# A change to a kernel

A Trainium2 kernel in raw Bass. Each change is traced through the code before it is run; then its result is given, and at the end why.

## The inputs

From the reference program:

~~~python
kernel_name = 'mk_adaln_d1_jaxref_r8_a5ae19'
~~~

The reference program's inputs, by name, type and shape:

~~~text
L0_attn_x: float32 [2, 1024, 128]
L0_attn_in_proj_f: float32 [512, 128]
L0_attn_conv_w_f: float32 [256, 4]
L0_attn_conv_b_f: float32 [256]
L0_attn_x_proj_f: float32 [96, 256]
L0_attn_dt_w_f: float32 [256, 64]
L0_attn_dt_b_f: float32 [256]
L0_attn_A_log_f: float32 [256, 16]
L0_attn_D_f: float32 [256]
L0_attn_out_proj_f: float32 [128, 256]
L0_attn_in_proj_b: float32 [512, 128]
L0_attn_conv_w_b: float32 [256, 4]
L0_attn_conv_b_b: float32 [256]
L0_attn_x_proj_b: float32 [96, 256]
L0_attn_dt_w_b: float32 [256, 64]
L0_attn_dt_b_b: float32 [256]
L0_attn_A_log_b: float32 [256, 16]
L0_attn_D_b: float32 [256]
L0_attn_out_proj_b: float32 [128, 256]
L0_attn_ln_w: float32 [128]
L0_attn_ln_b: float32 [128]
L0_ffn_Wg: float32 [8, 128]
L0_ffn_W1: float32 [8, 128, 512]
L0_ffn_b1: float32 [8, 512]
L0_ffn_W2: float32 [8, 512, 128]
L0_ffn_b2: float32 [8, 128]
L0_c: float32 [2, 128]
L0_wmod: float32 [128, 768]
~~~

## The kernel

This version passes the check below. Parts that the changes do not touch are left out, as marked.

~~~python
import numpy as np
import concourse.bass as bass
from concourse import mybir
from contextlib import ExitStack
NB, L, D = 2, 1024, 128
DI, DS, DC, DR = 256, 16, 4, 64
E, TOPK, F = 8, 64, 512
P = 128
NH = DI // P
NBLK = L // P
CH = 512
NCH = L // CH
BPC = CH // P
XD = DR + 2 * DS
NU = 2 * NB
NG = NU * DS
NT = NG * NH
PAD = DC - 1
FC = F // P
NPAIR = E // 2
EPS = 1e-5
NBIAS = 2 * NH
WPARTS = [("a_log", 2 * NH * DS), ("dskip", 2 * NH),
          ("in_x", 2 * DI), ("in_z", 2 * DI), ("xproj", 2 * NH * XD), ("outproj", 2 * NH * D),
          ("wg", E), ("b1", E * FC), ("b2", E), ("bias", 2 * NBIAS)]
WAT, WCOLS = {}, 0
# ... lines 27 to 29 left out
CONVW_COLS = 2 * DC * DI
DVE_BLOCKS, DVE_BLOCKS_SOFTPLUS, DVE_BLOCKS_LAST = 3, 4, 2
SP_FROM, SP_TO = 9, 13
def dve_blocks(g):
    u, s = divmod(g, DS)
    if u + 1 == NU:
        return DVE_BLOCKS_LAST
    return DVE_BLOCKS_SOFTPLUS if SP_FROM <= s < SP_TO else DVE_BLOCKS
FIRST_ITEMS = ([("X", 0), ("X", 2), ("X", 1), ("X", 3), ("B", 0), ("B", 1), ("BT", 0)]
               + [("DT", j) for j in range(4)] + [("DU", j) for j in range(4)])
LAST_ITEMS = [("YT", j) for j in range(4)] + [("O", j) for j in range(2)]
NORM_ITEMS = [("LT", 0), ("LT", 1), ("LG", 0), ("ST", 0), ("ST", 1), ("PT", 0)]
NORM_AT = {8: 0, 9: 1, 11: 2, 12: 3, 13: 4, 14: 5, 15: 6, 30: 7}
POW_AT = (9, 15)
NORM_ITEM_AT = {("LT", 0): 0, ("LT", 1): 1, ("LG", 0): 3, ("ST", 0): 7, ("ST", 1): 8, ("PT", 0): 31}
SOFTMAX_AT, CHOOSE_AT, SLOTS_AT = 6, 10, 28
CHOOSE_STEPS = [t for t in range(CHOOSE_AT, SLOTS_AT) if t % 9 != 0]
assert len(CHOOSE_STEPS) == 2 * (TOPK // 8)
def parts_of(kind):
    return 4 if kind == "X" else 2
def schedule():
    parts = [[] for _ in range(NT)]
    for u in range(NU):
        items = []
        if u + 1 < NU:
            items += [("X", 0, u + 1)]
            items += [(k, j, u - 1) for k, j in LAST_ITEMS] if u > 0 else [("Z", j, u) for j in range(4)]
            items += [("X", j, u + 1) for j in range(1, 4)]
            items += [("B", 0, u + 1), ("B", 1, u + 1), ("BT", 0, u + 1)]
            items += [("DT", j, u + 1) for j in range(4)] + [("Z", j, u + 1) for j in range(4)]
            items += [("DU", j, u + 1) for j in range(4)]
        at = NH * DS * u
        for it in items:
            for p in range(0, parts_of(it[0]), 2):
                parts[at] += [(it, p), (it, p + 1)]
                at += 1
        assert at <= NH * DS * (u + 1) - 2
    at = NH * DS * (NU - 1)
    for (k, j), t in NORM_ITEM_AT.items():
        parts[at + t] += [((k, j, 0), 0), ((k, j, 0), 1)]
    for k, j in LAST_ITEMS:
        t = min(t for t in range(3, NH * DS) if not parts[at + t])
        parts[at + t] += [((k, j, NU - 2), 0), ((k, j, NU - 2), 1)]
    ends = [[it for it, p in row if p == parts_of(it[0]) - 1] for row in parts]
    return parts, [row[0] if row else None for row in ends]
PARTS, ENDS = schedule()
LN_AT = 22
ORDER = [(k, j, 0) for k, j in FIRST_ITEMS]
ORDER += [it for it in ENDS if it is not None]
NLAST = len(ORDER)
ORDER += [(k, j, NU - 1) for k, j in LAST_ITEMS] + [(k, j, 1) for k, j in NORM_ITEMS]
NUMBER = {it: n for n, it in enumerate(ORDER)}
NFIRST = len(FIRST_ITEMS)
BY_ACT = ("B", "DU", "YT", "LT")
BY_DVE = ("X", "Z", "BT", "DT", "O", "LG", "ST", "PT")
def count_of(it, kinds):
    return sum(o[0] in kinds for o in ORDER[:NUMBER[it] + 1])
def finish_at(e):
    u, t = divmod(e, DS * NH)
    if u + 1 == NU or t not in (LN_AT + 1, LN_AT + 2):
        return ()
    return (0, 1) if t == LN_AT + 1 else (2, 3)
def build_block(nc, x_d, mod_d, wpack_d, bcast_d, dtw_d, w1_d, w2_d, crow_d, out_d):
    fp32 = mybir.dt.float32
    ALU = mybir.AluOpType
    ACT = mybir.ActivationFunctionType
    AX = mybir.AxisListType
    ctx = ExitStack()
    with ctx:
        def sb(name, shape):
            return ctx.enter_context(nc.sbuf_tensor(name, shape, fp32))
        def pb(name, shape):
            return ctx.enter_context(nc.psum_tensor(name, shape, fp32))
        def sem(name):
            return ctx.enter_context(nc.semaphore(name))
        x = sb("x", [P, NB, NBLK, D])
        acc = sb("acc", [P, NB, NBLK, D])
        hT = sb("hT", [P, NB, L + 2 * PAD])
        wp = sb("wp", [P, WCOLS])
        bias3 = ctx.enter_context(nc.sbuf_tensor("bias3", [3, 2, NH, P], mybir.dt.bfloat16))
        ones3 = ctx.enter_context(nc.sbuf_tensor("ones3", [3, 1], mybir.dt.bfloat16))
        part16 = ctx.enter_context(nc.sbuf_tensor("part16", [P, 2, NBIAS], mybir.dt.bfloat16))
        part32 = sb("part32", [P, NBIAS, 3])
        lnv = sb("lnv", [P, 2, D])
        dtw = sb("dtw", [DR, 2, DI])
        area1 = sb("area1", [P, 2, 2, NH, L])
        xc = [area1[:, p, 0] for p in range(2)]
        delta = [area1[:, p, 1] for p in range(2)]
        area2 = sb("area2", [P, 2, 2, NBLK, DI])
        duT = [area2[:, p, 0] for p in range(2)]
        gz = [area2[:, p, 1] for p in range(2)]
        bT = sb("bT", [P, 2, NBLK, DS])
        sp_e = sb("sp_e", [P, NH * NCH, CH])
        xdbl = sb("xdbl", [XD, L])
        th = sb("th", [P, CH])
        dA = sb("dA", [P, 3, L])
        dBuT = sb("dBuT", [P, 2, NBLK, DI])
        hc = sb("hc", [P, 3, L])
        area3 = sb("area3", [P, 6 + NH, L])
        hs = area3[:, 0:3, :]
        Cb = area3[:, 3:6, :]
        yg = area3[:, 6:6 + NH, :]
        sp_w = yg.rearrange("p h (c n) -> p (h c) n", c=NCH)
        wtap = sb("wtap", [P, 2, DC, DI])
        Aneg = sb("Aneg", [P, 2, NH, DS])
        dskip = sb("dskip", [P, 2, NH, P])
        ident = sb("ident", [P, P])
        ones = sb("ones", [1, P])
        scT = sb("scT", [P, 4, NB])
        modT = sb("modT", [P, 6, NB])
        g0 = sb("g0", [P, NB, D])
        g1 = sb("g1", [P, NB, D])
        b2g = sb("b2g", [P, NB, E])
        st = sb("st", [P, NB * NBLK, 6])
        mv = sb("mv", [P, NB * NBLK, 2])
        rstd = sb("rstd", [P, NB * NBLK])
        mhalf = sb("mhalf", [P, NB * NBLK])
        yT = pb("yT", [P, NH, NBLK, P])
        dBu = [pb(f"dBu{i}", [P, CH]) for i in range(3)]
        pro = pb("pro", [P, CH])
        def bank(it):
            n = NUMBER[it]
            if n >= NLAST:
                return [pro, dBu[1]][(n - NLAST) % 2]
            if n < NFIRST:
                return [pro, yT[:, 0, 0:BPC], yT[:, 0, BPC:NBLK], yT[:, 1, 0:BPC], yT[:, 1, BPC:NBLK]][n % 5]
            return pro
        def flat(b):
            return b[:, :] if len(b.shape) == 2 else b.rearrange("p n t -> p (n t)")
        def th_of(it):
            return th[:, :] if NUMBER[it] >= NFIRST else hs[:, 0, (NUMBER[it] % 2) * CH:(NUMBER[it] % 2 + 1) * CH]
        s_x = sem("x_loaded")
        s_w = sem("weights_loaded")
        s_m = sem("modulation_loaded")
        s_v = sem("ln_and_dt_weights_loaded")
        s_c = sem("consts_ready")
        xvar_ready = sem("xvar_ready")
        xrstd_ready = sem("xrstd_ready")
        tanhc_ready = sem("tanhc_ready")
        aexp_ready = sem("aexp_ready")
        siluc_ready = sem("siluc_ready")
        mod_ready = sem("mod_ready")
        gab_ready = sem("gab_ready")
        modt_ready = sem("modt_ready")
        xn_ready = sem("xn_ready")
        xn_turned = sem("xn_turned")
        ht_ready = sem("ht_ready")
        parts_ready = sem("bias_parts_ready")
        parts_turned = sem("bias_parts_turned")
        weights_ready = sem("weights_ready")
        bias_ready = sem("bias_ready")
        gab_kept = sem("gab_kept")
        pro_ready = sem("pro_ready")
        item_act = sem("item_act")
        item_dve = sem("item_dve")
        tanh_ready = sem("tanh_ready")
        ln_ready = sem("ln_ready")
        e_ready = sem("e_ready")
        w_ready = sem("w_ready")
        r_ready = sem("r_ready")
        delta_ready = sem("delta_ready")
        du_ready = sem("du_ready")
        c_stored = sem("c_stored")
        cb_ready = [sem(f"cb_ready{i}") for i in range(3)]
        da_ready = sem("da_ready")
        dbut_act = sem("dbut_act")
        dbut_dve = sem("dbut_dve")
        dbu_ready = sem("dbu_ready")
        scan_done = sem("scan_done")
        hc_done = sem("hc_done")
        yacc_done = sem("yacc_done")
        gate_done = sem("gate_done")
        act_step = sem("act_step")
        dve_step = sem("dve_step")
        var_ready = sem("var_ready")
        rstd_ready = sem("rstd_ready")
        lnx_ready = sem("lnx_ready")
        exp_ready = sem("exp_ready")
        sm_ready = sem("sm_ready")
        ones_ready = sem("ones_ready")
        pos_ready = sem("pos_ready")
        onehot_ready = sem("onehot_ready")
        gathered = sem("gathered")
        ext_ready = sem("ext_ready")
        slogits_ready = sem("slogits_ready")
        slots_shifted = sem("slots_shifted")
        slots_exp = sem("slots_exp")
        eot_ready = sem("eot_ready")
        eo_turned = sem("eo_turned")
        gcol_ready = sem("gcol_ready")
        up_ready = sem("up_ready")
        gelu_ready = sem("gelu_ready")
        turned = sem("onehot_turned")
        kept_act = sem("onehot_kept_act")
        kept_dve = sem("onehot_kept_dve")
        down_ready = sem("down_ready")
        eo_ready = sem("eo_ready")
        scattered = sem("scattered")
        x2_ready = sem("x2_ready")
        s_w1 = sem("w1_loaded")
        s_w2 = sem("w2_loaded")
        s_out = sem("out_stored")
        def w(name, n=None):
            return wp[:, WAT[name]:WAT[name] + (dict(WPARTS)[name] if n is None else n)]
        def down_bank(q):
            return dBu[0] if q % 2 == 0 else dBu[2]
        def up_bank(q):
            return flat(yT[:, 0, q % 2 * BPC:(q % 2 + 1) * BPC])
        def dtb(dr, half):
            at = WAT["bias"] + NBIAS + dr * NH + half
            return wp[:, at:at + 1]
        def unit(u):
            return u // 2, u % 2, u % 2
        def wait_item(eng, *it):
            if it[0] in BY_ACT:
                eng.wait_ge(item_act, count_of(it, BY_ACT))
            else:
                eng.wait_ge(item_dve, count_of(it, BY_DVE))
        def chunks(u):
            return range(NCH) if u % 2 == 0 else range(NCH - 1, -1, -1)
        def dt_count(j, u):
            return 4 * u + j + 1
        inx = w("in_x").rearrange("p (d c) -> p d c", d=2)
        wz = w("in_z").rearrange("p (d c) -> p d c", d=2)
# ... lines 254 to 280 left out
        eo = area3[:, 3, :].rearrange("p (b q h) -> p b q h", b=NB, q=NPAIR)
        lnx = sp_e[:, :, :].rearrange("p (b m) (n d) -> p b (m n) d", b=NB, n=BPC)
        eoT = hc[:, 0, 0:CH].rearrange("p (e k) -> p e k", e=E)
        slg = hc[:, 0, CH:CH + NB * NPAIR * E].rearrange("p (b q e) -> p b q e", b=NB, q=NPAIR)
# ... lines 285 to 297 left out
        def _(sp):
            def load_x(b):
                sp.dma_start(x[:, b], x_d[b].rearrange("(n p) d -> p n d", p=P)).then_inc(s_x, 16)
# ... lines 301 to 309 left out
            for g in range(NG):
                u, s = divmod(g, DS)
                if s == 0:
                    wait_item(sp, "B", 1, u)
                    sp.dma_start(crow_d[u], xdbl[DR + DS:XD, :]).then_inc(c_stored, 16)
                    sp.wait_ge(c_stored, 16 * (u + 1))
                if g >= 3:
                    sp.wait_ge(hc_done, NH * (g - 2))
                if g == NG - DS // 2:
                    wait_item(sp, "X", 3, NU - 1)
                    sp.wait_ge(var_ready, 2)
                    wait_item(sp, "LG", 0, 0)
                    for dst, lo, hi in ((w2a, 0, 4), (w2b, 4, 6), (w2c, 6, 8)):
                        sp.dma_start(dst, w2_d[lo:hi].rearrange("e (c p) h -> p e c h", p=P)).then_inc(s_w2, 16)
                sp.dma_start(Cb[:, g % 3, :], crow_d[u, s:s + 1, :].partition_broadcast(P)).then_inc(cb_ready[g % 3], 16)
            sp.wait_ge(dbu_ready, NCH * NT)
            sp.dma_start(w1s, w1_d.rearrange("e h f -> h e f")).then_inc(s_w1, 16)
            for b in range(NB):
                for c in range(NCH):
                    ns = slice(c * BPC, (c + 1) * BPC)
                    sp.wait_ge(x2_ready, NCH * b + c + 1)
                    sp.dma_start(out_d[b].rearrange("(n p) d -> p n d", p=P)[:, ns, :], x[:, b, ns, :]).then_inc(s_out, 16)
            sp.wait_ge(s_out, 16 * NB * NCH)
        @block.gpsimd
        def _(g_):
            g_.memset(ident[:, :], 0.0).then_inc(s_c, 1)
            g_.memset(ones[:, :], 1.0).then_inc(s_c, 1)
            g_.memset(mhalf[:, :], -0.5).then_inc(s_c, 1)
            g_.memset(ones3[:, :], 1.0).then_inc(s_c, 1)
            g_.memset(hT[:, :, :], 0.0).then_inc(s_c, 1)
            g_.memset(emask[:, :, :], 0.0).then_inc(s_c, 1)
            g_.iota(iotak[:, :], [[1, TOPK]], base=1, channel_multiplier=0,
                    allow_small_or_imprecise_dtypes=True).then_inc(s_c, 1)
            g_.wait_ge(s_c, 7)
            g_.affine_select(out=ident[:, :], in_=ident[:, :], compare_op=ALU.not_equal, fill=1.0, base=0,
                             pattern=[[-1, P]], channel_multiplier=1).then_inc(s_c, 1)
            g_.wait_ge(s_c, 8)
            g_.affine_select(out=emask[0:64, :, :], in_=emask[0:64, :, :], compare_op=ALU.not_equal, fill=1.0,
                             base=0, pattern=[[-2, NPAIR], [1, E]], channel_multiplier=0).then_inc(s_c, 1)
            g_.wait_ge(s_c, 9)
            g_.affine_select(out=emask[64:P, :, :], in_=emask[64:P, :, :], compare_op=ALU.not_equal, fill=1.0,
                             base=-1, pattern=[[-2, NPAIR], [1, E]], channel_multiplier=0).then_inc(s_c, 1)
            g_.wait_ge(s_c, 10)
            for b in range(NB):
                rs = slice(b * NBLK, (b + 1) * NBLK)
                g_.wait_ge(xvar_ready, b + 1)
                g_.tensor_tensor(rstd[:, rs], rstd[:, rs], mhalf[:, rs], ALU.pow).then_inc(xrstd_ready, 1)
            def pool_r(j, u):
                g_.wait_ge(w_ready, dt_count(j, u))
                g_.tensor_tensor(sp_w[:, j, :], sp_e[:, j, :], sp_w[:, j, :], ALU.subtract).then_inc(r_ready, 1)
            def pool_du(j, u):
                _, _, par = unit(u)
                half, c = divmod(j, NCH)
                g_.wait_ge(delta_ready, dt_count(j, u))
                g_.tensor_tensor(sp_w[:, j, :], delta[par][:, half, c * CH:(c + 1) * CH],
                                 xc[par][:, half, c * CH:(c + 1) * CH], ALU.mult).then_inc(du_ready, 1)
            pows = [0]
            def rstd_pow(b):
                pows[0] += 1
                g_.wait_ge(var_ready, pows[0])
                rs = slice(b * NBLK, (b + 1) * NBLK)
                g_.tensor_tensor(rstd[:, rs], rstd[:, rs], mhalf[:, rs], ALU.pow).then_inc(rstd_ready, 1)
            for j in range(4):
                pool_r(j, 0)
            for j in range(4):
                pool_du(j, 0)
            for e in range(NT):
                g = e // NH
                for j in finish_at(e):
                    pool_du(j, e // (DS * NH) + 1)
                g_.wait_ge(scan_done, NCH * (e + 1))
                g_.wait_ge(cb_ready[g % 3], 16 * (g // 3 + 1))
                if e >= 3:
                    g_.wait_ge(yacc_done, e - 2)
                g_.tensor_tensor(hc[:, e % 3, :], hs[:, e % 3, :], Cb[:, g % 3, :], ALU.mult).then_inc(hc_done, 1)
                if e >= 1 and ENDS[e - 1] is not None and ENDS[e - 1][0] == "DT":
                    pool_r(*ENDS[e - 1][1:])
                if e - NH * DS * (NU - 2) in POW_AT:
                    rstd_pow(0)
                if e == NH * DS * (NU - 1) + 2:
                    g_.memset(onesr[0], 1.0).then_inc(ones_ready, 1)
            g_.memset(onesr[1], 1.0).then_inc(ones_ready, 1)
            for n in range(2):
                rstd_pow(1)
        @block.scalar
        def _(act):
            cnt = [0]
            def then_wait(ins):
                cnt[0] += 1
                ins.then_inc(act_step, 1)
                act.wait_ge(act_step, cnt[0])
            act.wait_ge(s_m, 16)
            nc.scalar.activation(scT[:, 0, :], cT, ACT.Tanh, scale=0.5).then_inc(tanhc_ready, 1)
            act.wait_ge(s_w, 32)
            nc.scalar.activation(Aneg[:, :, :, :].rearrange("p a b c -> p (a b c)"), w("a_log"),
                                 ACT.Exp).then_inc(aexp_ready, 1)
            act.wait_ge(modt_ready, 1)
            act.wait_ge(s_c, 10)
            def modulate(b):
                act.wait_ge(xn_turned, b + 1)
                for c in range(NCH):
                    src = yT[:, 0, c * BPC:(c + 1) * BPC].rearrange("p n t -> p (n t)") if b == 0 else dBu[1 + c][:, :]
                    last = nc.scalar.activation(hT[:, b, PAD + c * CH:PAD + (c + 1) * CH], src, ACT.Identity,
                                                bias=modT[:, 0, b:b + 1], scale=modT[:, 1, b:b + 1])
                last.then_inc(ht_ready, 1)
            modulate(0)
            def item_a(kind, j, u):
                b, dr, par = unit(u)
                it = (kind, j, u)
                src = flat(bank(it))
                half, c = divmod(j, NCH)
                if kind not in ("BT", "O", "LG", "ST", "PT"):
                    act.wait_ge(pro_ready, NUMBER[it] + 1)
                if kind in ("X", "Z"):
                    if it in ORDER[2:NFIRST]:
                        wait_item(act, *ORDER[NUMBER[it] - 2])
                    nc.scalar.activation(th_of(it), src, ACT.Tanh).then_inc(tanh_ready, 1)
                elif kind == "B":
                    if u > 0:
                        act.wait_ge(c_stored, 16 * u)
                    nc.scalar.activation(xdbl[:, j * CH:(j + 1) * CH], src[0:XD, :], ACT.Copy).then_inc(item_act, 1)
                elif kind == "DT":
                    then_wait(nc.scalar.activation(sp_e[:, j, :], src, ACT.Abs, bias=dtb(dr, half)))
                    nc.scalar.activation(sp_e[:, j, :], sp_e[:, j, :], ACT.Exp, scale=-1.0).then_inc(e_ready, 1)
                elif kind == "DU":
                    nc.scalar.activation(duT[par][:, c * BPC:(c + 1) * BPC, half * P:(half + 1) * P],
# ... lines 436 to 441 left out
            def logs(u):
                for j in range(NH * NCH):
                    act.wait_ge(r_ready, dt_count(j, u))
                    nc.scalar.activation(sp_e[:, j, :], sp_e[:, j, :], ACT.Ln, bias=1.0).then_inc(ln_ready, 1)
            def exp_tile(e):
                u, s, half = e // (DS * NH), e // NH % DS, e % NH
                _, dr, par = unit(u)
                if s == 0:
                    act.wait_ge(delta_ready, dt_count(NCH * half + NCH - 1, u))
                if e >= 3:
                    act.wait_ge(scan_done, NCH * (e - 2))
                nc.scalar.activation(dA[:, e % 3, :], delta[par][:, half, :], ACT.Exp,
                                     scale=Aneg[:, dr, half, s:s + 1]).then_inc(da_ready, 1)
            def scale_block(g, n):
                u, s = divmod(g, DS)
                _, _, par = unit(u)
                return nc.scalar.activation(dBuT[:, g % 2, n, :], duT[par][:, n, :], ACT.Copy,
                                            scale=bT[:, par, n, s:s + 1])
            def scale_blocks(g, ns):
                u = g // DS
                if g % DS == 0:
                    wait_item(act, "DU", 3, u)
                    wait_item(act, "BT", 0, u)
                if g >= 2:
                    act.wait_ge(dbu_ready, NCH * NH * (g - 1))
                for n in ns:
                    last = scale_block(g, n)
                if n == NBLK - dve_blocks(g) - 1:
                    last.then_inc(dbut_act, 1)
            def logits_exp(b):
                wait_item(act, "LG", 0, b)
                rs = slice(b * NBLK, (b + 1) * NBLK)
                nc.scalar.activation(lg[:, rs, :], lg[:, rs, :], ACT.Exp).then_inc(exp_ready, 1)
# ... lines 475 to 482 left out
            for e in range(NT):
                g, half = divmod(e, NH)
                if e + 1 < NT:
                    exp_tile(e + 1)
                if g + 1 < NG:
                    na = NBLK - dve_blocks(g + 1)
                    scale_blocks(g + 1, range(na // 2) if half == 0 else range(na // 2, na))
                if e and ENDS[e - 1] is not None:
                    item_a(*ENDS[e - 1])
                if e % (DS * NH) == LN_AT and g // DS + 1 < NU:
                    logs(g // DS + 1)
                if e == NH * DS * (NU - 1) + SOFTMAX_AT - 1:
                    logits_exp(0)
            for k, j in LAST_ITEMS:
                item_a(k, j, NU - 1)
            def gathered_tokens(b):
                act.wait_ge(gathered, b + 1)
                nc.scalar.activation(exT[:, b, :], dBu[0][:, :], ACT.Identity,
                                     bias=modT[:, 3, b:b + 1], scale=modT[:, 4, b:b + 1]).then_inc(ext_ready, 1)
            def slots_softmax(b):
                act.wait_ge(slots_shifted, b + 1)
                nc.scalar.activation(slg[:, b], slg[:, b], ACT.Exp).then_inc(slots_exp, 1)
            def keep_turned(b, m):
                q, c = divmod(m, NCH)
                act.wait_ge(turned, b * 2 * NPAIR + m + 1)
                nc.scalar.activation(onehotT[:, b, q, c * BPC:(c + 1) * BPC, :], yT[:, 1, c * BPC:(c + 1) * BPC],
                                     ACT.Copy).then_inc(kept_act, 1)
            def keep_down(b, q):
                act.wait_ge(down_ready, b * NPAIR + q + 1)
                for e in (2 * q, 2 * q + 1):
                    last = nc.scalar.activation(eoT[:, e, :], down_bank(q)[:, e % 2 * TOPK:(e % 2 + 1) * TOPK], ACT.Identity,
                                                bias=b2g[:, b, e:e + 1], scale=modT[:, 5, b:b + 1])
                last.then_inc(eot_ready, 1)
            def hidden(b, q):
                act.wait_ge(up_ready, b * NPAIR + q + 1)
                if q >= 2:
                    act.wait_ge(down_ready, b * NPAIR + q - 1)
                for i in range(2):
                    for c in range(FC):
                        at = (i * FC + c) * TOPK
                        last = nc.scalar.activation(hid[:, q % 2, i, c, :], up_bank(q)[:, at:at + TOPK],
                                                    ACT.Gelu_apprx_tanh, bias=b1c[:, 2 * q + i, c:c + 1])
                last.then_inc(gelu_ready, 1)
            gathered_tokens(0)
            slots_softmax(0)
            def keep_eo(b, q):
                act.wait_ge(gcol_ready, 1)
                act.wait_ge(eo_turned, b * NPAIR + q + 1)
                nc.scalar.activation(eo[:, b, q, :], down_bank(q)[:, P:2 * P], ACT.Copy,
                                     scale=gcol[:, b, q:q + 1]).then_inc(eo_ready, 1)
# ... lines 533 to 554 left out
        def _(dve):
            cnt = [0]
            def step(ins):
                cnt[0] += 1
                ins.then_inc(dve_step, 1)
                dve.wait_ge(dve_step, cnt[0])
            def x_stats(b):
                rows = range(b * NBLK, (b + 1) * NBLK)
                rs = slice(b * NBLK, (b + 1) * NBLK)
                dve.wait_ge(s_x, 16 * (b + 1))
                for n in rows:
                    last = nc.vector.bn_stats(st[:, n, :], x[:, b, n % NBLK, :])
                step(last)
                for n in rows:
                    last = nc.vector.bn_aggr(mv[:, n, :], st[:, n, :])
                step(last)
                nc.vector.tensor_scalar(rstd[:, rs], mv[:, rs, 1], EPS, None, ALU.add).then_inc(xvar_ready, 1)
            def x_norm(b):
                dve.wait_ge(xrstd_ready, b + 1)
                for n in range(NBLK):
                    r = b * NBLK + n
                    last = nc.vector.tensor_scalar(acc[:, b, n, :], x[:, b, n, :], mv[:, r, 0:1], rstd[:, r:r + 1],
                                                   ALU.subtract, ALU.mult)
                last.then_inc(xn_ready, 1)
# ... lines 579 to 581 left out
            step(nc.vector.tensor_scalar(scT[:, 1, :], cT, 0.5, None, ALU.mult))
            step(nc.vector.scalar_tensor_tensor(scT[:, 2, :], scT[:, 0, :], 1.0, scT[:, 1, :], ALU.add, ALU.mult))
            for b in range(NB):
                last = nc.vector.tensor_copy(scB[:, b, :], scT[:, 2, b:b + 1].to_broadcast([P, P]))
# ... lines 586 to 597 left out
            step(nc.vector.tensor_copy(modT[:, :, :], pro[:, 0:6 * NB].rearrange("p (j b) -> p j b", j=6)))
            nc.vector.tensor_scalar(modT[:, 1, :], modT[:, 1, :], 1.0, None, ALU.add)
            nc.vector.tensor_scalar(modT[:, 4, :], modT[:, 4, :], 1.0, None, ALU.add).then_inc(modt_ready, 1)
            for dr in range(2):
                for k in range(DC):
# ... lines 603 to 608 left out
            def other_weights():
                nc.vector.tensor_scalar(wz, wz, 0.5, None, ALU.mult)
                dve.wait_ge(aexp_ready, 1)
                nc.vector.tensor_scalar(Aneg[:, :, :, :], Aneg[:, :, :, :], -1.0, None, ALU.mult)
                dve.wait_ge(s_c, 10)
                for dr in range(2):
                    for half in range(NH):
                        at = WAT["dskip"] + dr * NH + half
                        last = nc.vector.tensor_scalar(dskip[:, dr, half, :], ident[:, :], wp[:, at:at + 1], None, ALU.mult)
                last.then_inc(weights_ready, 1)
            def clamp_gate(out, g, sign, size):
                step(nc.vector.tensor_scalar(sign, g, 0.0, 2.0, ALU.is_ge, ALU.mult))
                step(nc.vector.scalar_tensor_tensor(size, g, -1.0, g, ALU.mult, ALU.max))
                step(nc.vector.tensor_scalar(size, size, 0.25, None, ALU.max))
                step(nc.vector.scalar_tensor_tensor(out, sign, -1.0, size, ALU.add, ALU.mult))
            def gates():
                dve.wait_ge(gab_ready, 1)
                step(nc.vector.tensor_copy(gtemp[:, 0, :], dBu[0][:, 0:NB * D]))
                clamp_gate(gtemp[:, 0, :], gtemp[:, 0, :], gtemp[:, 1, :], gtemp[:, 2, :])
                dve.wait_ge(s_v, 32)
                for b in range(NB):
                    ga = gtemp[:, 0, b * D:(b + 1) * D]
                    nc.vector.tensor_tensor(g1[:, b, :], ga, lnw, ALU.mult)
                    step(nc.vector.tensor_tensor(g0[:, b, :], ga, lnb, ALU.mult))
                clamp_gate(modT[:, 5, :], modT[:, 5, :], scT[:, 0, :], scT[:, 1, :])
                for b in range(NB):
                    last = nc.vector.tensor_scalar(b2g[:, b, :], w("b2"), modT[:, 5, b:b + 1], None, ALU.mult)
                last.then_inc(gab_kept, 1)
            def add_ln_b():
                for b in range(NB):
                    step(nc.vector.tensor_tensor(x[:, b], x[:, b], g0[:, b:b + 1, :].to_broadcast([P, NBLK, D]), ALU.add))
            def item_v(kind, j, u):
                b, dr, par = unit(u)
                it = (kind, j, u)
                src = flat(bank(it))
                half, c = divmod(j, NCH)
                if kind == "X":
                    dve.wait_ge(tanh_ready, count_of(it, ("X", "Z")))
                    nc.vector.scalar_tensor_tensor(xc[par][:, half, c * CH:(c + 1) * CH], th_of(it), 1.0, src,
                                                   ALU.add, ALU.mult).then_inc(item_dve, 1)
                elif kind == "Z":
                    dve.wait_ge(tanh_ready, count_of(it, ("X", "Z")))
                    nc.vector.scalar_tensor_tensor(gz[par][:, 2 * j:2 * j + 2, :].rearrange("p n d -> p (n d)"),
                                                   th_of(it), 1.0, src, ALU.add, ALU.mult).then_inc(item_dve, 1)
                elif kind == "BT":
                    dve.wait_ge(pro_ready, NUMBER[it] + 1)
                    nc.vector.tensor_copy(bT[:, par, :, :],
                                          src[:, 0:NBLK * 2 * DS].rearrange("p (n s) -> p n s", n=NBLK)[:, :, 0:DS]
                                          ).then_inc(item_dve, 1)
                elif kind == "DT":
                    out = delta[par][:, half, c * CH:(c + 1) * CH]
                    dve.wait_ge(e_ready, dt_count(j, u))
                    nc.vector.tensor_scalar(sp_w[:, j, :], sp_e[:, j, :], 1.0, -1.0, ALU.add, ALU.add).then_inc(w_ready, 1)
                    nc.vector.tensor_scalar(out, src, dtb(dr, half), 0.0, ALU.add, ALU.max).then_inc(item_dve, 1)
                elif kind == "LG":
                    rs = slice(u * NBLK, (u + 1) * NBLK)
                    logits = src[:, 0:NBLK * E].rearrange("p (r e) -> p r e", e=E)
                    dve.wait_ge(pro_ready, NUMBER[it] + 1)
                    step(nc.vector.tensor_reduce(lmax[:, rs], logits, AX.X, ALU.max))
                    nc.vector.tensor_tensor(lg[:, rs, :], logits, lmax[:, rs].unsqueeze(2).to_broadcast([P, NBLK, E]),
                                            ALU.subtract).then_inc(item_dve, 1)
                elif kind == "ST":
                    dve.wait_ge(pro_ready, NUMBER[it] + 1)
                    nc.vector.tensor_copy(smT[:, j * CH:(j + 1) * CH], src[0:E, :]).then_inc(item_dve, 1)
                elif kind == "PT":
                    dve.wait_ge(pro_ready, NUMBER[it] + 1)
                    nc.vector.tensor_copy(posT[:, u].rearrange("p n e -> p (n e)"), src[:, 0:NBLK * E]).then_inc(item_dve, 1)
                elif kind == "O":
                    dst = acc[:, b, j * BPC:(j + 1) * BPC, :].rearrange("p n d -> p (n d)")
                    dve.wait_ge(pro_ready, NUMBER[it] + 1)
                    if dr == 0:
                        nc.vector.tensor_copy(dst, src).then_inc(item_dve, 1)
                    else:
                        nc.vector.tensor_tensor(dst, src, dst, ALU.add).then_inc(item_dve, 1)
            def norm_stage(b, stage):
                rows = range(b * NBLK, (b + 1) * NBLK)
                rs = slice(b * NBLK, (b + 1) * NBLK)
                src = acc if stage < 5 else x
                if stage == 0:
                    wait_item(dve, "O", 1, 2 * b + 1)
                if stage in (0, 5):
                    for n in rows:
                        last = nc.vector.bn_stats(st[:, n, :], src[:, b, n % NBLK, :])
                    step(last)
                elif stage in (1, 6):
                    for n in rows:
                        last = nc.vector.bn_aggr(mv[:, n, :], st[:, n, :])
                    step(last)
                    nc.vector.tensor_scalar(rstd[:, rs], mv[:, rs, 1], EPS, None, ALU.add).then_inc(var_ready, 1)
                elif stage in (2, 7):
                    dve.wait_ge(rstd_ready, 2 * b + (1 if stage == 2 else 2))
                    dst = acc if stage == 2 else lnx
                    for r in rows:
                        last = nc.vector.tensor_scalar(dst[:, b, r % NBLK, :], src[:, b, r % NBLK, :], mv[:, r, 0:1],
                                                       rstd[:, r:r + 1], ALU.subtract, ALU.mult)
                    if stage == 2:
                        step(last)
                    else:
                        last.then_inc(lnx_ready, 1)
                elif stage == 3:
                    step(nc.vector.tensor_tensor(acc[:, b], acc[:, b], g1[:, b:b + 1, :].to_broadcast([P, NBLK, D]),
                                                 ALU.mult))
                elif stage == 4:
                    step(nc.vector.tensor_tensor(x[:, b], x[:, b], acc[:, b], ALU.add))
            def finish_delta(j, u):
                _, _, par = unit(u)
                half, c = divmod(j, NCH)
                out = delta[par][:, half, c * CH:(c + 1) * CH]
                wait_item(dve, "DT", j, u)
                dve.wait_ge(ln_ready, dt_count(j, u))
                step(nc.vector.tensor_tensor(sp_e[:, j, :], sp_e[:, j, :], sp_w[:, j, :], ALU.add))
                nc.vector.tensor_tensor(out, out, sp_e[:, j, :], ALU.add).then_inc(delta_ready, 1)
            def scale_blocks(g):
                u, s = divmod(g, DS)
                _, _, par = unit(u)
                if s == 0:
                    wait_item(dve, "DU", 3, u)
                    wait_item(dve, "BT", 0, u)
                if g >= 2:
                    dve.wait_ge(dbu_ready, NCH * NH * (g - 1))
                for n in range(NBLK - dve_blocks(g), NBLK):
                    last = nc.vector.tensor_scalar(dBuT[:, g % 2, n, :], duT[par][:, n, :],
                                                   bT[:, par, n, s:s + 1], None, ALU.mult)
                last.then_inc(dbut_dve, 1)
            def scan_chunk(e, i):
                u, q = e // (DS * NH), NCH * e + i
                c = chunks(u)[i]
                if i == 0:
                    dve.wait_ge(da_ready, e + 1)
                    if e >= 3:
                        dve.wait_ge(hc_done, e - 2)
                dve.wait_ge(dbu_ready, q + 1)
                if i:
                    dve.wait_ge(scan_done, q)
                lo, hi = c * CH, (c + 1) * CH
                if u % 2 == 0:
                    init = hs[:, e % 3, lo - 1:lo] if i else 0.0
                    nc.vector.tensor_tensor_scan(hs[:, e % 3, lo:hi], dA[:, e % 3, lo:hi], dBu[q % 3][:, :],
                                                 init, ALU.mult, ALU.add).then_inc(scan_done, 1)
                else:
                    init = hs[:, e % 3, hi:hi + 1] if i else 0.0
                    nc.vector.tensor_tensor_scan(hs[:, e % 3, lo:hi][:, ::-1], dA[:, e % 3, lo:hi][:, ::-1],
                                                 dBu[q % 3][:, ::-1], init, ALU.mult, ALU.add).then_inc(scan_done, 1)
            def gate(u, half):
                _, _, par = unit(u)
                dve.wait_ge(yacc_done, NH * DS * (u + 1) - (NH - 1 - half))
                wait_item(dve, "Z", 3, u)
                at = gz[par][:, :, half * P:(half + 1) * P]
                nc.vector.tensor_tensor(at, yT[:, half], at, ALU.mult).then_inc(gate_done, 1)
            def softmax(b):
                rs = slice(b * NBLK, (b + 1) * NBLK)
                dve.wait_ge(exp_ready, b + 1)
                step(nc.vector.tensor_reduce(lsum[:, rs], lg[:, rs, :], AX.X, ALU.add))
                step(nc.vector.reciprocal(lsum[:, rs], lsum[:, rs]))
                nc.vector.tensor_tensor(sm[:, b], lg[:, rs, :], lsum[:, rs].unsqueeze(2).to_broadcast([P, NBLK, E]),
                                        ALU.mult).then_inc(sm_ready, 1)
            def choose(b, k):
                r, marking = divmod(k, 2)
                src = smT if r == 0 else smW[b]
                if k == 0:
                    wait_item(dve, "ST", 1, b)
                if not marking:
                    step(nc.vector.max(top8[:, r, :], src))
                else:
                    step(nc.vector.match_replace(smW[b], top8[:, r, :], src, -1.0))
            def slots(b, stage):
                if stage == 0:
                    step(nc.vector.tensor_scalar(smT, smW[b], 0.0, None, ALU.is_lt))
                elif stage == 1:
                    dve.wait_ge(ones_ready, b + 1)
                    step(nc.vector.tensor_tensor_scan(smW[b], onesr[b], smT, 0.0, ALU.mult, ALU.add))
                else:
                    nc.vector.tensor_tensor(smW[b], smW[b], smT, ALU.mult).then_inc(pos_ready, 1)
            def build_onehot(b, ns):
                wait_item(dve, "PT", 0, b)
                for n in ns:
                    nc.vector.tensor_tensor(onehot[:, b, n, :].rearrange("p (e k) -> p e k", e=E),
                                            posT[:, b, n, :].unsqueeze(2).to_broadcast([P, E, TOPK]),
                                            iotak[:, :].unsqueeze(1).to_broadcast([P, E, TOPK]),
                                            ALU.is_equal).then_inc(onehot_ready, 1)
            def slots_shift(b):
                slogits = dBu[0][:, 0:NPAIR * E].rearrange("p (q e) -> p q e", e=E)
                dve.wait_ge(slogits_ready, b + 1)
                step(nc.vector.tensor_reduce(smax[:, b], slogits, AX.X, ALU.max))
                nc.vector.tensor_tensor(slg[:, b], slogits, smax[:, b].unsqueeze(2).to_broadcast([P, NPAIR, E]),
                                        ALU.subtract).then_inc(slots_shifted, 1)
            def slots_weights(b):
                dve.wait_ge(slots_exp, b + 1)
                step(nc.vector.tensor_reduce(smax[:, b], slg[:, b], AX.X, ALU.add))
                step(nc.vector.reciprocal(smax[:, b], smax[:, b]))
                step(nc.vector.tensor_tensor(gtmp[:, b], slg[:, b], emask[:, :, :], ALU.mult))
                step(nc.vector.tensor_reduce(gcol[:, b], gtmp[:, b], AX.X, ALU.add))
                ins = nc.vector.tensor_tensor(gcol[:, b], gcol[:, b], smax[:, b], ALU.mult)
                if b == 0:
                    ins.then_inc(gcol_ready, 1)
                else:
                    step(ins)
            def add_experts(b):
                for c in range(NCH):
                    dve.wait_ge(scattered, NCH * b + c + 1)
                    ns = slice(c * BPC, (c + 1) * BPC)
                    nc.vector.tensor_tensor(x[:, b, ns, :], yT[:, 0, ns, :], x[:, b, ns, :], ALU.add).then_inc(x2_ready, 1)
            for k, j in FIRST_ITEMS:
                if (k, j) == ("DU", 0):
# ... lines 813 to 825 left out
            for e in range(NT):
                g, half = divmod(e, NH)
                u, s = divmod(g, DS)
                scan_chunk(e, 0)
                if u > 0 and e % (NH * DS) in (1, 2):
                    gate(u - 1, e % (NH * DS) - 1)
                for j in finish_at(e):
                    finish_delta(j, u + 1)
                if e and ENDS[e - 1] is not None:
                    item_v(*ENDS[e - 1])
                scan_chunk(e, 1)
                if half == 0 and g + 1 < NG:
                    scale_blocks(g + 1)
                if e - NH * DS * (NU - 2) in NORM_AT:
                    norm_stage(0, NORM_AT[e - NH * DS * (NU - 2)])
                if u == NU - 1:
                    t = e % (NH * DS)
                    if t == SOFTMAX_AT:
# ... lines 844 to 849 left out
            build_onehot(0, range(0, 6))
            gate(NU - 1, 0)
            gate(NU - 1, 1)
            build_onehot(0, range(6, NBLK))
            for k, j in LAST_ITEMS:
                item_v(k, j, NU - 1)
            for stage in range(8):
                if stage == 2:
# ... lines 858 to 874 left out
            def keep_down(b, q):
                dve.wait_ge(down_ready, b * NPAIR + q + 1)
                for e in (2 * q, 2 * q + 1):
                    last = nc.vector.tensor_scalar(eoT[:, e, :], down_bank(q)[:, e % 2 * TOPK:(e % 2 + 1) * TOPK], modT[:, 5, b:b + 1],
                                                   b2g[:, b, e:e + 1], ALU.mult, ALU.add)
                last.then_inc(eot_ready, 1)
            def keep_eo(b, q):
                dve.wait_ge(eo_turned, b * NPAIR + q + 1)
                nc.vector.tensor_scalar(eo[:, b, q, :], down_bank(q)[:, P:2 * P], gcol[:, b, q:q + 1], None,
                                        ALU.mult).then_inc(eo_ready, 1)
# ... lines 885 to 896 left out
        def _(pe):
            def mm(out, lhsT, rhs, start, stop):
                return nc.tensor.matmul(out, lhsT, rhs, start=start, stop=stop, skip_group_check=True)
            def turn(out, in_, start, idn=None):
                return nc.tensor.matmul(out, in_, ident[:, :] if idn is None else idn, start=start, stop=True,
                                        is_transpose=True, skip_group_check=True)
            pe.wait_ge(s_c, 10)
# ... lines 904 to 907 left out
            def turn_xn(b):
                pe.wait_ge(xn_ready, b + 1)
                for n in range(NBLK):
                    dst = yT[:, 0, n, :] if b == 0 else dBu[1 + n // BPC][:, n % BPC * P:(n % BPC + 1) * P]
                    last = turn(dst, acc[:, b, n, :], True)
                last.then_inc(xn_turned, 1)
# ... lines 914 to 925 left out
            def item_t(it, part):
                kind, j, u = it
                b, dr, par = unit(u)
                n_it = NUMBER[it]
                dst = flat(bank(it))
                half, c = divmod(j, NCH)
                if part == 0 and n_it >= 5:
                    wait_item(pe, *ORDER[n_it - (5 if n_it < NFIRST else 1 if n_it < NLAST + 1 else 2)])
# ... lines 934 to 960 left out
                elif kind == "DU":
                    if part == 0:
                        pe.wait_ge(du_ready, dt_count(j, u))
                    for i in (2 * part, 2 * part + 1):
                        last = turn(dst[:, i * P:(i + 1) * P], sp_w[:, j, i * P:(i + 1) * P], True)
                elif kind == "YT":
                    if part == 0:
# ... lines 968 to 1001 left out
                if part == parts_of(kind) - 1:
                    last.then_inc(pro_ready, 1)
            def dbu_chunk(e, i):
                u, half = e // (DS * NH), e % NH
# ... lines 1006 to 1016 left out
            def y_start(u, half):
                _, dr, par = unit(u)
                if u > 0:
                    pe.wait_ge(gate_done, NH * (u - 1) + half + 1)
                for n in range(NBLK):
                    mm(yT[:, half, n, :], xc[par][:, half, n * P:(n + 1) * P], dskip[:, dr, half, :],
                       n % BPC == 0, True)
            def y_add(e):
                half = e % NH
                pe.wait_ge(hc_done, e + 1)
                for n in range(NBLK):
                    last = turn(yT[:, half, n, :], hc[:, e % 3, n * P:(n + 1) * P], False)
                last.then_inc(yacc_done, 1)
# ... lines 1030 to 1041 left out
            for e in range(NT):
                u, t = divmod(e, DS * NH)
                for i in range(NCH):
                    if e + 1 < NT:
# ... lines 1046 to 1052 left out
            def gather(b, ns):
                for n in ns:
                    pe.wait_ge(onehot_ready, b * NBLK + n + 1)
                    last = mm(dBu[0][:, :], lnx[:, b, n, :], onehot[:, b, n, :], n == 0, n == NBLK - 1)
                if n == NBLK - 1:
                    last.then_inc(gathered, 1)
            def slot_logits(b):
                pe.wait_ge(ext_ready, b + 1)
                for q in range(NPAIR):
                    last = mm(dBu[0][:, q * E:(q + 1) * E], exT[:, b, q * P:(q + 1) * P], w("wg"), True, True)
                last.then_inc(slogits_ready, 1)
            def up(b, q):
                if q >= 2:
                    pe.wait_ge(gelu_ready, b * NPAIR + q - 1)
                for i in range(2):
                    for c in range(FC):
                        at = (i * FC + c) * TOPK
                        e = 2 * q + i
                        last = mm(up_bank(q)[:, at:at + TOPK], w1s[:, e, c * P:(c + 1) * P],
                                  exT[:, b, e * TOPK:(e + 1) * TOPK], True, True)
                last.then_inc(up_ready, 1)
            def down(b, q):
                pe.wait_ge(gelu_ready, b * NPAIR + q + 1)
                if q == 0:
                    pe.wait_ge(slots_shifted, b + 1)
                if q >= 2:
                    pe.wait_ge(eo_ready, b * NPAIR + q - 1)
                for i in range(2):
                    e = 2 * q + i
                    for c in range(FC):
                        last = mm(down_bank(q)[:, e % 2 * TOPK:(e % 2 + 1) * TOPK], w2s[e][:, c, :], hid[:, q % 2, i, c, :],
                                  c == 0, c == FC - 1)
                last.then_inc(down_ready, 1)
            def turn_onehot(b, m):
                q, c = divmod(m, NCH)
                if b == 0 and m >= 2:
                    pe.wait_ge(kept_act, m - 1)
                elif b == 1 and m < 2:
                    pe.wait_ge(kept_act, 2 * NPAIR)
                elif b == 1:
                    pe.wait_ge(kept_dve if c else kept_act, (0 if c else 2 * NPAIR) + m // 2)
                for n in range(c * BPC, (c + 1) * BPC):
                    last = turn(yT[:, 1, n, :], onehot[:, b, n, q * P:(q + 1) * P], True)
                last.then_inc(turned, 1)
            def turn_eo(b, q):
                pe.wait_ge(eot_ready, b * NPAIR + q + 1)
                last = turn(down_bank(q)[:, P:2 * P], eoT[:, 2 * q:2 * q + 2, :].rearrange("p e k -> p (e k)"), True)
                last.then_inc(eo_turned, 1)
# ... lines 1101 to 1120 left out
            def norm_items(items):
                for k, j in items:
                    for part in range(parts_of(k)):
                        item_t((k, j, 1), part)
# ... lines 1125 to 1143 left out
            for k, j in LAST_ITEMS:
                for part in range(parts_of(k)):
                    item_t((k, j, NU - 1), part)
            gather(0, range(4, NBLK))
            slot_logits(0)
# ... lines 1149 to 1165 left out
def kernel(**inputs):
# ... lines 1167 to 1169 left out
    def both(name, lay):
        return [lay(a[f"L0_attn_{name}_{d}"]) for d in "fb"]
    def halves(m):
        return m.reshape(NH, P, -1).transpose(1, 0, 2).reshape(P, -1)
    wpack = np.concatenate(
        both("A_log", halves) + both("D", halves)
# ... lines 1176 to 1186 left out
    aps = [nc.dram_tensor(k, v.shape, mybir.dt.from_np(v.dtype), kind="ExternalInput").ap() for k, v in arrays.items()]
    crow = nc.dram_tensor("c_rows", (NU, DS, L), mybir.dt.float32, kind="Internal").ap()
    out = nc.dram_tensor("out", (NB, L, D), mybir.dt.float32, kind="ExternalOutput").ap()
    build_block(nc, *aps, crow, out)
    r = run_bass_kernel_spmd(nc, [arrays], core_ids=[0])
    return r.results[0]["out"]
~~~

## The check

Each version is built for the chip and then run in the instruction-level simulator with its race detector on. The run must end, and the outputs must be finite and agree with the reference within bounds. A version can fail by a data race, a semaphore race, a deadlock, NaN or inf, wrong values, a read of memory that it has not written, or a refusal by the build. The simulator fills memory that was never written with NaN and refuses most reads of bytes that still belong to an earlier tile.

## Change 1, to the kernel above

~~~diff
--- before.py
+++ after.py
@@ -84,11 +84,15 @@
 BY_DVE = ("X", "Z", "BT", "DT", "O", "LG", "ST", "PT")
 def count_of(it, kinds):
     return sum(o[0] in kinds for o in ORDER[:NUMBER[it] + 1])
+def two_steps(e, start):
+    u, t = divmod(e, DS * NH)
+    if u + 1 == NU or t not in (start, start + 1):
+        return ()
+    return (0, 1) if t == start else (2, 3)
+def log_at(e):
+    return two_steps(e, LN_AT + 1)
 def finish_at(e):
-    u, t = divmod(e, DS * NH)
-    if u + 1 == NU or t not in (LN_AT + 1, LN_AT + 2):
-        return ()
-    return (0, 1) if t == LN_AT + 1 else (2, 3)
+    return two_steps(e, LN_AT + 2)
 def build_block(nc, x_d, mod_d, wpack_d, bcast_d, dtw_d, w1_d, w2_d, crow_d, out_d):
     fp32 = mybir.dt.float32
     ALU = mybir.AluOpType
@@ -186,6 +190,7 @@
         ln_ready = sem("ln_ready")
         e_ready = sem("e_ready")
         w_ready = sem("w_ready")
+        log_ready = sem("log_ready")
         r_ready = sem("r_ready")
         delta_ready = sem("delta_ready")
         du_ready = sem("du_ready")
@@ -355,8 +360,13 @@
                 g_.wait_ge(xvar_ready, b + 1)
                 g_.tensor_tensor(rstd[:, rs], rstd[:, rs], mhalf[:, rs], ALU.pow).then_inc(xrstd_ready, 1)
             def pool_r(j, u):
+                g_.wait_ge(e_ready, dt_count(j, u))
+                g_.tensor_scalar(sp_w[:, j, :], sp_e[:, j, :], 1.0, -1.0, ALU.add, ALU.add).then_inc(w_ready, 1)
                 g_.wait_ge(w_ready, dt_count(j, u))
                 g_.tensor_tensor(sp_w[:, j, :], sp_e[:, j, :], sp_w[:, j, :], ALU.subtract).then_inc(r_ready, 1)
+            def pool_log(j, u):
+                g_.wait_ge(ln_ready, dt_count(j, u))
+                g_.tensor_tensor(sp_e[:, j, :], sp_e[:, j, :], sp_w[:, j, :], ALU.add).then_inc(log_ready, 1)
             def pool_du(j, u):
                 _, _, par = unit(u)
                 half, c = divmod(j, NCH)
@@ -372,11 +382,15 @@
             for j in range(4):
                 pool_r(j, 0)
             for j in range(4):
+                pool_log(j, 0)
+            for j in range(4):
                 pool_du(j, 0)
             for e in range(NT):
                 g = e // NH
                 for j in finish_at(e):
                     pool_du(j, e // (DS * NH) + 1)
+                for j in log_at(e):
+                    pool_log(j, e // (DS * NH) + 1)
                 g_.wait_ge(scan_done, NCH * (e + 1))
                 g_.wait_ge(cb_ready[g % 3], 16 * (g // 3 + 1))
                 if e >= 3:
@@ -658,7 +672,6 @@
                 elif kind == "DT":
                     out = delta[par][:, half, c * CH:(c + 1) * CH]
                     dve.wait_ge(e_ready, dt_count(j, u))
-                    nc.vector.tensor_scalar(sp_w[:, j, :], sp_e[:, j, :], 1.0, -1.0, ALU.add, ALU.add).then_inc(w_ready, 1)
                     nc.vector.tensor_scalar(out, src, dtb(dr, half), 0.0, ALU.add, ALU.max).then_inc(item_dve, 1)
                 elif kind == "LG":
                     rs = slice(u * NBLK, (u + 1) * NBLK)
@@ -715,8 +728,7 @@
                 half, c = divmod(j, NCH)
                 out = delta[par][:, half, c * CH:(c + 1) * CH]
                 wait_item(dve, "DT", j, u)
-                dve.wait_ge(ln_ready, dt_count(j, u))
-                step(nc.vector.tensor_tensor(sp_e[:, j, :], sp_e[:, j, :], sp_w[:, j, :], ALU.add))
+                dve.wait_ge(log_ready, dt_count(j, u))
                 nc.vector.tensor_tensor(out, out, sp_e[:, j, :], ALU.add).then_inc(delta_ready, 1)
             def scale_blocks(g):
                 u, s = divmod(g, DS)
~~~

### Trace

1. Hunks in order.
   - `two_steps`, `log_at`, `finish_at`: the finish moves from t = 23, 24 to t = 24, 25. `log_at` takes t = 23, 24.
   - `log_ready` is a new semaphore.
   - `pool_r` gains a `tensor_scalar` from sp_e[j] into sp_w[j], with wait `e_ready` and increment `w_ready`.
   - `pool_log` is new: sp_e[j] += sp_w[j] after `ln_ready`, then `log_ready`.
   - The Pool prologue gains four `pool_log`. The Pool loop calls `log_at` after `finish_at`.
   - DVE "DT" loses its sp_w write.
   - `finish_delta` waits on `log_ready` and loses the add into sp_e.

2. Operands. `g_.tensor_scalar` and the new `g_.tensor_tensor` use only sp_e and sp_w (area3 rows 6 and 7), both fp32 in SBUF, [128, 512]. The Trainium skill ("PSUM — Partial Sum Buffer") bars GpSimd from PSUM. The PSUM read of `src` stays on DVE, in the max with `dtb`. Legal, and no space is added beyond one semaphore.

3. Inside `pool_r`. Can the subtract read sp_w before the first Pool op has finished? `g_.wait_ge(w_ready, dt_count(j, u))` stands between them, and only Pool increments `w_ready`, once per j, in order 1..16. For j = 0, u = 0 it waits for 1; for j = 3, u = 3 for 16. The printed waits on `w_ready` are all here. Closed by that wait.

4. The input of the moved op. ACT writes sp_e by Abs, waits `act_step`, then writes Exp with `e_ready`. Pool waits `e_ready` for the same count. ACT's Ln overwrites sp_e[j] only after `r_ready`, which follows both Pool reads. DVE no longer reads sp_e there, so no reader is missed.

5. `pool_log` reads sp_e after Ln (`ln_ready`). Its sp_w comes from Pool's own subtract: `r_ready` → ACT Ln → `ln_ready` → Pool. This is a completion chain, not mere Pool order. It ends in `log_ready`, and DVE then reads sp_e. `out` was written by the DT item, covered by `wait_item(dve, "DT", j, u)`. The lost `step` protected only the sp_e add that has left DVE.

6. Overwrites of sp_w. `pool_du(j)` waits `delta_ready`, whose increment follows `log_ready`, hence the read in `pool_log`. In the next unit, does Pool's earlier write hit sp_w while PE still turns it, or hit yg while an "O" matmul reads it? DT(j, u+1) is after DU(·, u) and after the O items in `ORDER`. ACT's Abs waits `pro_ready` for DT's number, and TensorE matmuls complete in program order, as the Trainium skill ("TensorE: Matmul & The Clock Gate") states. So `e_ready` implies those reads are over. The operands of the "O" matmul are in left-out lines, but the ordering covers any of them.

7. The reverse direction: ACT's next write to yg (YT) against Pool's sp_w accesses. `pool_log` → `log_ready` → `delta_ready` is waited for by `exp_tile` at s == 0, at counts dt_count(1, u) and dt_count(3, u). `pool_du` → `du_ready` → PE DU → `pro_ready` → ACT. Ordered. The same `delta_ready` wait guards ACT's next Abs into sp_e against DVE's last read.

8. lnx aliases sp_e. `norm_stage(0, 7)` runs at e = 64 + 30 = 94. The finishes of unit 3 are now at e = 88 and 89, and DVE waited `log_ready` 13..16 there. So the Pool writes to sp_e are complete, and the DVE reads are earlier on the same in-order queue with further waited steps between. No later DT exists for a unit above 3.

9. Placement of items. With u = 0: X0 t 0-1, Z 2-5, X1-3 6-11, B/B/BT 12-14, DT 15-18, Z 19-22, DU 23-26. With u = 1, 2: DT 17-20, Z 21-24, DU 25-28. `pool_r` for the last DT runs at Pool t = 21 or earlier, before `logs` at ACT t = 22.

10. Loop order for u = 0. Pool t = 23: `pool_log(0,1)` needs `ln_ready` 5, 6, given at ACT t = 22; then hc(23) needs scan_done 48. Does scan (23, 1) on DVE need anything later of Pool? DVE t = 23 no longer finishes; it waits hc_done 21 only. Pool t = 24: `pool_du(0,1)` precedes `pool_log(2,3)`. It needs delta_ready 5, 6 from DVE t = 24, which needs log_ready 5, 6, already given. Then logs 2, 3 give 7, 8, and DVE t = 25 meets them. No cycle between Pool and DVE.

11. PE is tighter. DU(0, 1) sits in PARTS[23] and waits du_ready 5. This now comes from Pool t = 24, thus from DVE after `scan_chunk(24, 0)`, which waits dbu_ready 49. That chunk is `dbu_chunk(24, 0)`, issued in PE step 23. Does it come before the DU part in that step? The printed loop opens `for i in range(NCH): if e + 1 < NT:`, which suggests the chunk comes first, but the rest is left out. If chunk (24, 0) comes first, its further needs are met: bank dBu[0] is last used by q = 45 (e = 22), and the g = 12 blocks come from ACT steps 22 and 23 (before item_a) and DVE step 22. da_ready 25 comes from ACT step 23.

12. Other pieces of that chain: DVE step 24 also waits hc_done 22, and Pool is already past hc(21). Pool's hc(23) waits yacc_done 21, old additions. DU(1, 1) at PE step 24 uses the same Pool step. DU(2, 1) at step 25 needs Pool step 25 and DVE scan (25, 0), whose chunk PE issued in step 24. Units 1 and 2 start DU at t = 25, with more slack. So only step 23 of unit 0 depends on the unseen order.

13. Prologue. Pool runs four `pool_r`, four `pool_log`, four `pool_du`. `pool_log(0)` needs ACT's Ln, which needs only r_ready 1. DVE DT items depend only on `e_ready` and `pro_ready`, so banks are freed without Pool. DVE finishes need log_ready 1..4, given before any `pool_du`. The call lines of DVE at `("DU", 0)` are left out, as are the aliases of `gtemp` and `scB`. Whether those overlap area3 rows 6 and 7 cannot be read, and no printed line shows an overlap.

14. Values. (e + 1) - 1, e - w, Ln(1 + e) + r and the final addition are the same arithmetic in the same order. Pool computes this elementwise work in fp32.

15. Weighing. No printed line yields a fault. The riskiest new access is Pool's earlier write of sp_w in `pool_r`, closed by `g_.wait_ge(e_ready, dt_count(j, u))` through `pro_ready`. What remains is the PE order in step 23, where a hang would need the DU part ahead of `dbu_chunk(24, 0)`, and unseen prologue aliases. The forecast is that the version will pass.

Verdict before the run: it passes the check (chance of passing: 85 in 100).

### Result

The version passed the check. It also gave the right result on a Trainium2 chip.

## Why change 1 passed

A near version failed with a data race:

~~~text
PsumBankConflict: PSUM bank conflict (core 0): Activation READ(yT) and the earlier DVE READ(yT) both use PSUM bank 1, partitions 0-31, and nothing orders them: the earlier instruction is DVE instruction #100 and engine Activation is only synchronized with DVE instructions through #98.
[cut]
~~~

From that version to this one:

~~~diff
--- before.py
+++ after.py
@@ -672,5 +672,5 @@
                 elif kind == "DT":
                     out = delta[par][:, half, c * CH:(c + 1) * CH]
-                    dve.wait_ge(pro_ready, NUMBER[it] + 1)
+                    dve.wait_ge(e_ready, dt_count(j, u))
                     nc.vector.tensor_scalar(out, src, dtb(dr, half), 0.0, ALU.add, ALU.max).then_inc(item_dve, 1)
                 elif kind == "LG":
~~~

The place where it could most easily break is the DVE "DT" item. With the `sp_w` write moved to Pool, its remaining `tensor_scalar(out, src, ...)` reads no `sp_e`, so `dve.wait_ge(e_ready, dt_count(j, u))` looks spare. It is not. ACT's `Abs` reads the same PSUM `src`, waits on `act_step`, and only then runs the `Exp` that increments `e_ready`. The wait therefore puts DVE's read of the bank after ACT's.

The near version waited on `pro_ready` there. That shows only that PE has filled the bank, so both engines could read it together. Its message names this: an Activation READ and an earlier DVE READ of `yT`, bank 1, partitions 0-31, unordered. The pair is likely `DT` 0 of unit 0, number 7 in `ORDER`, whose bank is `yT[:, 0, BPC:NBLK]`.

The deciding rule stands in the Trainium skill ("PSUM — Partial Sum Buffer") and the message applies it: two engines may not use one bank and quadrant at once, two reads included. In the kernel before change 1 the same wait stood before the removed write and covered both instructions.

The moved arithmetic holds through `e_ready`, `w_ready`, `r_ready`, `ln_ready`, `log_ready` and `delta_ready`. The near version on a chip: not run.

The trace in hindsight. The forecast was right. Steps 3 to 7 decided it by closing the SBUF chain between Pool, ACT and DVE. 

The trace missed the PSUM risk. Step 2 says the read of `src` "stays on DVE", and step 4 uses `e_ready` only for Pool and `sp_e`. Neither asks what keeps ACT's `Abs` and DVE's read of one bank apart. Step 13 names `e_ready` for the DT items without that role.

Step 11 rested on the left-out PE order in step 23, and step 13 on unseen prologue aliases. The run met no hang and no race, which settles both doubts for this version.

To carry over. When work moves off an engine, check each wait left beside the removed instruction for a second duty, in particular whether it keeps two engines' reads of one PSUM bank and quadrant apart. A wait on the PE's fill does not order the two readers.
